# A change to a kernel

A Trainium2 kernel in raw Bass for eight cores. Each change is traced through the code before it is run; then its result is given, and at the end why.

## The inputs

From the reference program:

~~~python
kernel_name = 'mk_dlrm_tower_d1_rec_r8_d5b4e5'
~~~

The reference program's inputs, by name, type and shape, before any split over the cores:

~~~text
dense_ctx: float32 [2048, 16]
ids: int32 [2048, 32]
tbl_0: float32 [1000, 32]
tbl_1: float32 [1000, 32]
tbl_2: float32 [1000, 32]
tbl_3: float32 [125000, 32]
tbl_4: float32 [1000, 32]
tbl_5: float32 [125000, 32]
tbl_6: float32 [1000, 32]
tbl_7: float32 [12500, 32]
tbl_8: float32 [1000, 32]
tbl_9: float32 [125000, 32]
tbl_10: float32 [12500, 32]
tbl_11: float32 [12500, 32]
tbl_12: float32 [125000, 32]
tbl_13: float32 [1000, 32]
tbl_14: float32 [12500, 32]
tbl_15: float32 [125000, 32]
tbl_16: float32 [125000, 32]
tbl_17: float32 [12500, 32]
tbl_18: float32 [1250, 32]
tbl_19: float32 [125000, 32]
tbl_20: float32 [1250, 32]
tbl_21: float32 [12500, 32]
tbl_22: float32 [12500, 32]
tbl_23: float32 [1000, 32]
tbl_24: float32 [1250, 32]
tbl_25: float32 [1250, 32]
tbl_26: float32 [1000, 32]
tbl_27: float32 [1250, 32]
tbl_28: float32 [1000, 32]
tbl_29: float32 [1000, 32]
tbl_30: float32 [1250, 32]
tbl_31: float32 [1000, 32]
W_top1: float32 [145, 512]
b_top1: float32 [512]
W_top2: float32 [512, 256]
b_top2: float32 [256]
W_top3: float32 [256, 1]
L0_rec_W0: float32 [128, 1024]
L0_rec_b0: float32 [128]
L0_rec_W1: float32 [128, 2048]
L0_rec_b1: float32 [128]
L0_rec_W2: float32 [1, 2048]
L0_rec_b2: float32 [1]
~~~

## The kernel

This version passes the check below. Parts that the changes do not touch are left out, as marked.

~~~python
import numpy as np
import concourse.bass as bass
from concourse import mybir
from contextlib import ExitStack
F32 = mybir.dt.float32
F32R = mybir.dt.float32r
I32 = mybir.dt.int32
ALU = mybir.AluOpType
ACT = mybir.ActivationFunctionType
AX = mybir.AxisListType
CORES = 8
B, F, D = 2048 // CORES, 32, 32
O = 128
H = O // 2
DENSE, HID1, HID2 = 16, 512, 256
T = 512
SB = T // D
NQ = B // SB
QUAD = 4
NK = NQ // QUAD
REP = 128 // F
ROT_PAIRS = F // REP // 2
GATHERS = SB * F // 128
SHIFT_S, SHIFT_HALF = 4, F // 2
SHIFT0 = [t % 4 + SHIFT_HALF * (t // 4) for t in range(2 * ROT_PAIRS)]
ROT = 2 * ROT_PAIRS
W0_TILES, W1_TILES, W2_TILES = 4, 16, QUAD
W1_SPLIT = W1_TILES // 2 + 2
AHEAD = 2
PICKED = [None, 0, 1, ROT // 2, 2, 3]
PICKS = len(PICKED)
W = GATHERS * D
LAYER1 = [("L1", u, half, 0) for u in range(ROT_PAIRS) for half in range(2)]
STREAM = LAYER1[0:4] + [("L0", 0, 0, 2)] + LAYER1[4:6] + [("L0", 1, 0, 2)] + LAYER1[6:8]
FIRST_STREAMS = {0: LAYER1[0:6] + [("L0", 0, 0, 1), ("L0", 1, 0, 1)] + LAYER1[6:8],
                 1: (LAYER1[0:2] + [("L0", 0, 0, 1), ("L0", 1, 0, 1)] + LAYER1[2:6] + [("L0", 0, 0, 2)] + LAYER1[6:8]
                     + [("L0", 1, 0, 2)])}
def forms_of(entry):
    kind, u, half, _ = entry
    return "split" if kind == "L1" and half == 1 and u >= 1 else "whole"
P_RING, PART_RING = 8, 4
X_RING, XG_RING, XQ_RING, XREP_RING, DIRECT_RING = 3, 4, 3, 2, 3
LOW_BACK = 2
AT_Z0, AT_Z1 = 3, 6
AT_H1LO, AT_DIRECT = 7, 7
AT_V, AT_LAST_V = 7, 6
LAST_Z2_BY_ACT, LAST_Z2_BY_DVE = (0, 1), (2, 3)
AT_X_MAIN = {(0, 7): 1, (1, 4): 2, (1, 11): 3, **{(q, 9): q + AHEAD for q in range(2, NQ - AHEAD)}}
FIRST_Z0 = {0: 8, 1: 5}
Z2_PRODUCT, Z2_SUM, Z2_OUT = (1, 3), (1, 5), (1, 6)
WARM_UP, WARM_KEEP = 9, 1
W1_PARTS, W2_PARTS = (0, 1), (0, 7)
TOP_LOAD_STEP = 2
XS_AT = {0: [3], 1: [6], 3: [8], 4: [9], 5: [10, 11], 6: [12], 7: [13], 8: [14], 9: [15]}
XS_LATE = {0: [4, 5], 1: [7]}
XQ_AT = {1: [0, 1, 2, 3, 4, 5], 2: [6, 7], 4: [8], 5: [9], 6: [10, 11], 7: [12], 8: [13], 9: [14], 10: [15]}
def gather_after(q, g):
    if q < QUAD:
        return None if q < 3 else 1 + g // 2
    n = (q - QUAD) * GATHERS + g
    return 2 + 7 * n // 8 if q < 2 * QUAD else 20 + 2 * (n - QUAD * GATHERS)
LAST_DENSE = (NQ - 1, 6)
TO_HID1, TO_HID2, TO_Y = [(13, 9), (14, 1), (14, 2), (14, 3)], (15, 3), (15, 5)
HID1_OUT, HID2_OUT, Y_OUT = {(14, 3): (0, 1), (14, 7): (2, 3)}, (15, 6), (15, 7)
MLP_BLOCKS = [(0, 3 * QUAD * SB), (3 * QUAD * SB, B)]
class Slot:
    def __init__(self, entry, step, at):
        self.kind, self.u, self.half, ahead = entry
        self.split = forms_of(entry) == "split"
        self.step, self.at = step, at
        self.q = step + ahead
def all_slots():
    slots = [Slot(e, -1, u) for u, e in enumerate([("L0", 0, 0, 1), ("L0", 1, 0, 1)])]
    for q in range(NQ):
        stream = FIRST_STREAMS.get(q, STREAM if q + AHEAD < NQ else LAYER1)
        slots += [Slot(e, q, at) for at, e in enumerate(stream)]
    part = 0
    for n, x in enumerate(slots):
        x.n = n + 1
        part += x.split
        x.part = part
    return slots
SLOTS = all_slots()
STEPS = {q: [x for x in SLOTS if x.step == q] for q in range(-1, NQ)}
PARTS = [x for x in SLOTS if x.split]
FIRST_L1 = next(x.n for x in SLOTS if x.kind == "L1")
def slot_of(kind, q, u, half=0):
    return next(x for x in SLOTS if (x.kind, x.q, x.u, x.half) == (kind, q, u, half))
def last_of(kind, q):
    return [x for x in SLOTS if (x.kind, x.q) == (kind, q)][-1]
def windows(xs, q, first, rows):
    return bass.AP(tensor=xs.tensor, offset=xs.offset + (2 * F * q + first) * T,
                   ap=[[T, F], [SHIFT_S * T, REP], [1, rows * T]])
def scratch_rows(xs, q, n):
    return bass.AP(tensor=xs.tensor, offset=xs.offset + 2 * F * q * T + GATHERS * D * n,
                   ap=[[T, F], [F * T, 2], [1, GATHERS * D]])
def px_unit(q):
    return q if q < QUAD else QUAD - 1 + q // QUAD
def last_chunk(unit):
    return unit if unit < QUAD else QUAD * (unit - QUAD + 2) - 1
PX_AT = {(0, 6): 1, (1, 2): 2, (1, 9): 3, **{(QUAD * k - AHEAD, 8): QUAD - 1 + k for k in range(1, NK)}}
def build(nc, table, ids, dense_ctx, w0_d, w0x_d, w1_d, w2_d, bias_d, ones_d, pick_d,
          W_top1, b_top1, W_top2, b_top2, W_top3, out):
    ctx = ExitStack()
    with ctx:
        def sb(name, shape, dt=F32):
            return ctx.enter_context(nc.sbuf_tensor(name, shape, dt))
        def ps(name, shape):
            return ctx.enter_context(nc.psum_tensor(name, shape, F32))
        def sem(name):
            return ctx.enter_context(nc.semaphore(name))
        xs = nc.dram_tensor("x_scratch", (NQ, 2 * F, T), F32).ap()
        ids_t = sb("ids_t", [128, NQ * GATHERS + 1], I32)
        idx, base = ids_t[:, 0:NQ * GATHERS], ids_t[:, NQ * GATHERS:NQ * GATHERS + 1]
        XG = sb("XG", [128, XG_RING, GATHERS * D])
# ... lines 116 to 118 left out
        hT_rows = sb("hT_rows", [128, T])
        hT = hT_rows[0:H, :]
        hrep = sb("hrep", [128, 2, 2, T])
        P = sb("P", [128, P_RING, 2, T])
        Phi, Plo = sb("Phi", [128, PART_RING, 2, T], F32R), sb("Plo", [128, PART_RING, 2, T], F32R)
        PX = sb("PX", [128, T])
# ... lines 125 to 128 left out
        Qp = sb("Qp", [128, T])
        ones = sb("ones", [128, QUAD])
        z2m = sb("z2m", [128, NK, QUAD, SB // REP, REP])
        feat = sb("feat", [128, B])
        w0x = sb("w0x", [128, 2, 4, 128])
        w0x_sum, w0x_low = sb("w0x_sum", [128, 4, 128]), sb("w0x_low", [128, 2, 128])
        W0xhi, W0xmix = sb("W0xhi", [128, 4, 128], F32R), sb("W0xmix", [128, 2, 128], F32R)
# ... lines 136 to 138 left out
        W2hi, W2lo = sb("W2hi", [128, W2_TILES, 128], F32R), sb("W2lo", [128, W2_TILES, 128], F32R)
        bias = sb("bias", [128, 3])
        b0t, b1t, b2t = (bias[:, n:n + 1] for n in range(3))
        W2f = sb("W2f", [H, 128])
        wt1, wtz = sb("wt1", [128, HID1]), sb("wtz", [128, HID1])
        wtd, denseT = hT_rows[H:H + DENSE, 0:HID1], h1f_rows[H:H + DENSE, 0:B]
        wt2, wt3 = sb("wt2", [128, HID1 // 128, HID2]), sb("wt3", [128, HID2 // 128, 1])
        bt1, bt2 = sb("bt1", [128, HID1 // 128]), sb("bt2", [128, HID2 // 128])
        hid1, hid2 = sb("hid1", [128, HID1 // 128, B]), sb("hid2", [128, HID2 // 128, B])
        y = xrep[0:1, 0, 0:B]
        w0a, w0b = (hid1[:, 2 * n:2 * n + 2, :].rearrange("p k n -> p (k n)").rearrange("p (t n) -> p t n", n=128)
                    for n in range(2))
        w2 = hid2[:, :, :].rearrange("p k n -> p (k n)").rearrange("p (t n) -> p t n", n=128)
        pick = P[:, P_RING - 1, :, :].rearrange("p t n -> p (t n)").rearrange("p (k n) -> p k n", n=128)
        pz0, picked_banks = ps("pz0", [128, 2, T]), ps("picked_banks", [128, 6, T])
        pz1, pV, pM = (picked_banks[:, 2 * n:2 * n + 2, :] for n in range(3))
        def by_blocks(a):
            return a.rearrange("p (n c) -> p n c", n=REP)
        def piece(k, n):
            if k < QUAD:
                return picked_banks[:, n, W * k:W * k + W]
            return picked_banks[:, QUAD + n // 2, 2 * W * (n % 2) + W * (k - QUAD):2 * W * (n % 2) + W * (k - QUAD) + W]
        second_banks = picked_banks[:, QUAD:6, :].rearrange("p b (n t c) -> p (b n) t c", n=2, c=W)
        def picked(k):
            return picked_banks[:, 0:REP, W * k:W * k + W] if k < QUAD else second_banks[:, :, k - QUAD, :]
        picked_pair = picked_banks[:, 0:REP, W:3 * W].rearrange("p n (t c) -> p t n c", c=W)
        def copy_of(k):
            return by_blocks(xrep[:, 0, :] if k == 0 else xrot[:, 0, PICKED[k], :])
        idx_loaded, idx_ready = sem("idx_loaded"), sem("idx_ready")
        w0_loaded, w0x_loaded, w2_loaded, bias_loaded = (sem("w0_loaded"), sem("w0x_loaded"), sem("w2_loaded"),
                                                         sem("bias_loaded"))
        top_loaded, w1f_loaded = sem("top_loaded"), sem("w1f_loaded")
        w2f_loaded, pick_loaded = sem("w2f_loaded"), sem("pick_loaded")
        pick_done, pick_first, copied = sem("pick_done"), sem("pick_first"), sem("copied")
        h_spread, warm_zero = sem("h_spread"), sem("warm_zero")
        w0_sum, w_hi, w_low_rows, w_lo, z2m_zero = (sem("w0_sum"), sem("w_hi"), sem("w_low_rows"), sem("w_lo"),
                                                    sem("z2m_zero"))
        xg_gathered = [sem(f"xg_gathered{r}") for r in range(XG_RING)]
        xs_written = [sem(f"xs_written{r}") for r in range(XG_RING)]
        xq_loaded = [sem(f"xq_loaded{r}") for r in range(XQ_RING)]
        xqrot_loaded = sem("xqrot_loaded")
        xrep_loaded = [sem(f"xrep_loaded{r}") for r in range(XREP_RING)]
        early_loaded = [sem(f"early_loaded{r}") for r in range(X_RING)]
        across_loaded = {q: sem(f"across_loaded{q}") for q in (1, 2)}
        late_loaded = [sem(f"late_loaded{r}") for r in range(X_RING)]
        h_made = sem("h_made")
        h_loaded = [sem(f"h_loaded{r}") for r in range(2)]
        made = sem("made")
        hi_ready, lo_ready, main_done = sem("hi_ready"), sem("lo_ready"), sem("main_done")
        px_made, pxhi_ready, pxlo_ready = sem("px_made"), sem("pxhi_ready"), sem("pxlo_ready")
        z0_done, z0_read, z1_read = sem("z0_done"), sem("z0_read"), sem("z1_read")
        h1_ready, h1lo_ready, direct_used = sem("h1_ready"), sem("h1lo_ready"), sem("direct_used")
        v_done, q_done, ones_loaded = sem("v_done"), sem("q_done"), sem("ones_loaded")
        z2_sum, z2_ready = sem("z2_sum"), sem("z2_ready")
        hid1_done, hid1_act = sem("hid1_done"), sem("hid1_act")
        hid2_done, hid2_act = sem("hid2_done"), sem("hid2_act")
        y_done, y_copied, stored = sem("y_done"), sem("y_copied"), sem("stored")
        TOP_LOADS = 8
        def gathered(q):
            return xg_gathered[q % XG_RING], 16 * GATHERS * (q // XG_RING + 1)
        def written(q):
            return xs_written[q % XG_RING], 16 * REP * (q // XG_RING + 1)
        def write_scratch(engine, q, parts):
            engine.wait_ge(*gathered(q))
            for n in parts:
                engine.dma_start(scratch_rows(xs, q, n), XG[F * n:F * n + F, q % XG_RING, :].unsqueeze(1)
                                 .broadcast_to([F, 2, GATHERS * D])).then_inc(xs_written[q % XG_RING], 16)
        def turn(q, ring):
            return 16 * (q // ring + 1)
        def turn_past_first(q, ring):
            return 16 * ((q + ring - 1) // ring)
        def z2_of(rows, k):
            return pV[rows, k % 2, 0:SB // REP * QUAD].rearrange("p (n c) -> p c n", c=QUAD)
        def hid1_psum(blk, m):
            first, end = MLP_BLOCKS[blk]
            n = end - first
            if blk == 0:
                return pM[:, m // 2, n * (m % 2):n * (m % 2) + n]
            return pM[:, m, 0:n] if m < 2 else pz0[:, m % 2, 0:n]
        def hid2_psum(blk, m):
            first, end = MLP_BLOCKS[blk]
            return (pz1 if blk else pM)[:, m, 0:end - first]
        block = ctx.enter_context(nc.Block())
        @block.sync
        def _(sp):
            def load_xrep(q):
                if q >= XREP_RING:
                    sp.wait_ge(made, last_of("L0", q - XREP_RING).n)
                    if q - XREP_RING < QUAD:
                        sp.wait_ge(px_made, q - XREP_RING + 1)
                sp.wait_ge(*written(q))
                sp.dma_start(xrep[:, q % XREP_RING, :], xs[q, 0:F, :].unsqueeze(1).broadcast_to([F, REP, T])
                             ).then_inc(xrep_loaded[q % XREP_RING], 16)
            def load_early(q):
                if q >= X_RING:
                    sp.wait_ge(made, slot_of("L1", q - X_RING, 1, 1).n)
                sp.wait_ge(*written(q))
                sp.dma_start(xrot[:, q % X_RING, 0:ROT // 2, :].rearrange("p r t -> p (r t)"),
                             windows(xs, q, SHIFT0[0], ROT // 2)).then_inc(early_loaded[q % X_RING], 16)
            def load_across(q):
                sp.wait_ge(*written(q))
                sp.dma_start(xrot[:, q % X_RING, ROT // 2, :], windows(xs, q, SHIFT0[ROT // 2], 1)).then_inc(across_loaded[q], 16)
            def load_late(q):
                if q >= X_RING:
                    sp.wait_ge(made, last_of("L1", q - X_RING).n)
                    if q - X_RING < QUAD:
                        sp.wait_ge(px_made, q - X_RING + 1)
                sp.wait_ge(*written(q))
                first = ROT // 2 + (q < X_RING)
                sp.dma_start(xrot[:, q % X_RING, first:ROT, :].rearrange("p r t -> p (r t)"),
                             windows(xs, q, SHIFT0[first], ROT - first)).then_inc(late_loaded[q % X_RING], 16)
            def load_xq(q):
                k, c = divmod(q, QUAD)
                rows = slice(F * c, F * c + F)
                if k >= XQ_RING:
                    sp.wait_ge(q_done, k - XQ_RING + 1)
                sp.wait_ge(*written(q))
                sp.dma_start(XQ[rows, k % XQ_RING, :], xs[q, 0:F, :]).then_inc(xq_loaded[k % XQ_RING], 16)
                if k >= 1:
                    if k >= 2:
                        sp.wait_ge(px_made, QUAD + k - 1)
                    sp.dma_start(XQrot[rows, :], xs[q, F // 2:F // 2 + F, :]).then_inc(xqrot_loaded, 16)
            def load_top(n):
                to, of = [(wt1[:, :], W_top1[0:128, :]),
                          (wtz[:, :], W_top1[128:129, :].broadcast_to([128, HID1])),
                          (wtd, W_top1[129:129 + DENSE, :]),
                          (denseT, dense_ctx),
                          (wt2[:, :, :], W_top2.rearrange("(k p) n -> p k n", p=128)),
                          (wt3[:, :, :], W_top3.rearrange("(k p) n -> p k n", p=128)),
                          (bt1[:, :], b_top1.rearrange("(m p) -> p m", p=128)),
                          (bt2[:, :], b_top2.rearrange("(m p) -> p m", p=128))][n]
                sp.dma_start(to, of, allow_slow_non_contiguous=True).then_inc(top_loaded, 16)
            sp.dma_start(ids_t[:, :], ids).then_inc(idx_loaded, 16)
            sp.wait_ge(idx_loaded, 16)
            sp.dma_start(P[:, P_RING - 1, :, :].rearrange("p t n -> p (t n)"), pick_d).then_inc(pick_loaded, 16)
            write_scratch(sp, 0, range(REP))
            sp.dma_start(W1f[:, :, :], w1_d).then_inc(w1f_loaded, 16)
            load_late(0)
            write_scratch(sp, 1, range(REP))
            load_xrep(1)
            load_early(1)
            load_across(1)
            write_scratch(sp, 2, range(REP))
            load_xrep(2)
# ... lines 283 to 300 left out
            for blk, (first, end) in enumerate(MLP_BLOCKS):
                sp.wait_ge(y_copied, blk + 1)
                sp.dma_start(out[first:end, :].rearrange("n o -> o n"), y[:, first:end]).then_inc(stored, 16)
            sp.wait_ge(stored, 16 * len(MLP_BLOCKS))
        @block.gpsimd
        def _(pool):
            def gather(q, g):
                if q == 1 and g == 0:
                    pool.wait_ge(pick_done, 3)
                if q >= XG_RING and g == 0:
                    pool.wait_ge(*written(q - XG_RING))
                after = gather_after(q, g)
                if after is not None:
                    pool.wait_ge(made, after)
                n = q * GATHERS + g
                nc.gpsimd.indirect_dma_start(XG[:, q % XG_RING, D * g:D * g + D], None, table,
                                             bass.IndirectOffsetOnAxis(ap=idx[:, n:n + 1], axis=0)
                                             ).then_inc(xg_gathered[q % XG_RING], 16)
# ... lines 319 to 323 left out
        def _(dve):
            def product(x):
                ring = x.n - 1
                if ring >= P_RING:
                    before = SLOTS[ring - P_RING]
                    if before.split:
                        dve.wait_ge(lo_ready, before.part)
                    else:
                        dve.wait_ge(main_done, before.n)
                pair = xrot[:, x.q % X_RING, 2 * x.u:2 * x.u + 2, :]
                if 2 * x.u >= ROT // 2:
                    dve.wait_ge(late_loaded[x.q % X_RING], turn(x.q, X_RING))
                    if x.q in across_loaded:
                        dve.wait_ge(across_loaded[x.q], 16)
                if x.q == 0:
                    dve.wait_ge(copied, PICKS if x.kind == "L1" else (1, 3)[x.u])
                elif 2 * x.u < ROT // 2:
                    dve.wait_ge(early_loaded[x.q % X_RING], turn_past_first(x.q, X_RING))
                if x.kind == "L1" and x.q == 0:
                    dve.wait_ge(h_spread, x.half + 1)
                    other = pV[:, x.half, :]
                elif x.kind == "L1":
                    dve.wait_ge(h_loaded[x.q % 2], 2 * turn_past_first(x.q, 2))
                    other = hrep[:, x.q % 2, x.half, :]
                else:
                    other = xrep[:, x.q % XREP_RING, :]
                    if x.q == 0:
                        if x.u == 0:
                            pair = picked_pair
                            other = by_blocks(other).unsqueeze(1).broadcast_to([128, 2, REP, W])
                            nc.vector.tensor_tensor(P[:, ring % P_RING, :, :].rearrange("p t (n c) -> p t n c", n=REP),
                                                    pair, other, ALU.mult).then_inc(made, 1)
                            return
                    else:
                        dve.wait_ge(xrep_loaded[x.q % XREP_RING], turn_past_first(x.q, XREP_RING))
                nc.vector.tensor_tensor(P[:, ring % P_RING, :, :], pair,
                                        other.unsqueeze(1).broadcast_to([128, 2, T]), ALU.mult).then_inc(made, 1)
            def low_part(x):
                if not x.split:
                    return
                dve.wait_ge(hi_ready, x.part)
                whole = P[:, (x.n - 1) % P_RING, :, :]
                r = (x.part - 1) % PART_RING
                nc.vector.tensor_tensor(Plo[:, r, :, :], whole, Phi[:, r, :, :].bitcast(F32),
                                        ALU.subtract).then_inc(lo_ready, 1)
            def px_product(unit):
                if unit >= 1:
                    dve.wait_ge(pxlo_ready, unit)
                if unit < QUAD:
# ... lines 373 to 379 left out
                    else:
                        dve.wait_ge(late_loaded[unit % X_RING], turn(unit, X_RING))
                    dve.wait_ge(xrep_loaded[unit % XREP_RING], turn_past_first(unit, XREP_RING))
                    one = xrep[:, unit % XREP_RING, :]
                    other = xrot[:, unit % X_RING, ROT // 2, :]
                else:
                    k = unit - QUAD + 1
                    dve.wait_ge(xqrot_loaded, 16 * QUAD * k)
                    dve.wait_ge(xq_loaded[k % XQ_RING], QUAD * turn(k, XQ_RING))
                    one, other = XQ[:, k % XQ_RING, :], XQrot[:, :]
                nc.vector.tensor_tensor(PX[:, :], one, other, ALU.mult).then_inc(px_made, 1)
            def px_low(unit):
                dve.wait_ge(pxhi_ready, unit + 1)
                nc.vector.tensor_tensor(PXlo[:, unit % 2, :], PX[:, :], PXhi[:, unit % 2, :].bitcast(F32),
                                        ALU.subtract).then_inc(pxlo_ready, 1)
            def h1_low(q):
                dve.wait_ge(h1_ready, q + 1)
                nc.vector.tensor_tensor(h1[H:128, :], h1f, h1[0:H, :].bitcast(F32),
                                        ALU.subtract).then_inc(h1lo_ready, 1)
            def direct_sum(q):
                dve.wait_ge(z0_read, q + 1)
                dve.wait_ge(z1_read, q + 1)
                nc.vector.tensor_reduce(feat[:, SB * q:SB * q + SB],
                                        direct[:, q % DIRECT_RING, :].rearrange("p (b d) -> p b d", d=D),
                                        AX.X, ALU.add).then_inc(direct_used, 1)
            def z2_product(k):
                if k >= 1:
                    dve.wait_ge(z2_sum, k)
                dve.wait_ge(v_done, QUAD * (k + 1))
                dve.wait_ge(xq_loaded[k % XQ_RING], QUAD * turn(k, XQ_RING))
                nc.vector.tensor_tensor(Qp[:, :], pV[:, k % 2, :], XQ[:, k % XQ_RING, :], ALU.mult).then_inc(q_done, 1)
            nc.vector.memset(Qp[:, :], 0.0).then_inc(warm_zero, 1)
            dve.wait_ge(idx_loaded, 16)
# ... lines 413 to 415 left out
            dve.wait_ge(w0x_loaded, 16)
            nc.vector.tensor_tensor(w0x_sum[:, :, :], w0x[:, 0, :, :], w0x[:, 1, :, :], ALU.add).then_inc(w0_sum, 1)
            nc.vector.memset(z2m[:, :, :, :, :], 0.0).then_inc(z2m_zero, 1)
            dve.wait_ge(w_hi, 1)
# ... lines 420 to 428 left out
            def w1_low():
                dve.wait_ge(w_hi, 2)
                dve.wait_ge(w1f_loaded, 16)
                nc.vector.tensor_tensor(W1lo[:, :, :], W1f[:, W1_SPLIT:W1_TILES, :], W1hi[:, :, :].bitcast(F32),
                                        ALU.subtract).then_inc(w_lo, 1)
            def w2_low():
                dve.wait_ge(w_hi, 3)
                dve.wait_ge(w2_loaded, 16)
                nc.vector.tensor_tensor(W2lo[:, :, :], w2, W2hi[:, :, :].bitcast(F32), ALU.subtract).then_inc(w_lo, 1)
            order = [x for q in range(NQ) for x in STEPS[q]]
            behind = [None] * LOW_BACK + order
            for q in range(NQ):
                for x in STEPS[q]:
# ... lines 442 to 453 left out
                    if q >= 1 and x.at == AT_H1LO:
                        h1_low(q - 1)
                    if q >= 1 and x.at == AT_DIRECT:
                        direct_sum(q - 1)
                    if q >= QUAD and (q % QUAD, x.at) == Z2_PRODUCT:
                        z2_product(q // QUAD - 1)
            for x in order[-LOW_BACK:]:
# ... lines 461 to 469 left out
        def _(act):
            def high_part(x):
                if not x.split:
                    return
                if x.part > PART_RING:
                    act.wait_ge(main_done, PARTS[x.part - 1 - PART_RING].n)
                act.wait_ge(made, x.n)
                whole = P[:, (x.n - 1) % P_RING, :, :]
                nc.scalar.copy(Phi[:, (x.part - 1) % PART_RING, :, :], whole).then_inc(hi_ready, 1)
            def px_high(unit):
                act.wait_ge(px_made, unit + 1)
                if unit >= 2:
                    act.wait_ge(z0_done, last_chunk(unit - 2) + 1)
                nc.scalar.copy(PXhi[:, unit % 2, :], PX[:, :]).then_inc(pxhi_ready, 1)
            def z0_out(q):
                act.wait_ge(z0_done, q + 1)
                if q == 1:
                    act.wait_ge(h_spread, 2)
                elif q >= 2:
                    act.wait_ge(h_loaded[(q - 1) % 2], 2 * turn_past_first(q - 1, 2))
                nc.scalar.activation(hT, pz0[0:H, q % 2, :], ACT.Relu,
                                     bias=b0t[0:H, :]).then_inc(h_made, 1)
                if q >= DIRECT_RING:
                    act.wait_ge(direct_used, q - DIRECT_RING + 1)
                nc.scalar.activation(direct[0:H, q % DIRECT_RING, :], pz0[H:128, q % 2, :], ACT.Relu,
                                     bias=b0t[H:128, :]).then_inc(z0_read, 1)
            def spread_h(q):
                act.wait_ge(h_made, q + 1)
                if q >= 2:
                    act.wait_ge(made, last_of("L1", q - 2).n)
                for half in range(2):
                    act.dma_start(hrep[:, q % 2, half, :], hT[F * half:F * half + F, :].unsqueeze(1)
                                  .broadcast_to([F, REP, T])).then_inc(h_loaded[q % 2], 16)
            def z1_out(q):
                act.wait_ge(main_done, last_of("L1", q).n)
                z = pz1[:, q % 2, :]
                if q >= 1:
                    act.wait_ge(v_done, q)
                if q + 1 < NQ:
                    nc.scalar.activation(h1[0:H, :], z[0:H, :], ACT.Relu, bias=b1t[0:H, :])
                nc.scalar.activation(h1f, z[0:H, :], ACT.Relu, bias=b1t[0:H, :]).then_inc(h1_ready, 1)
                nc.scalar.activation(direct[H:128, q % DIRECT_RING, :], z[H:128, :], ACT.Relu,
                                     bias=b1t[H:128, :]).then_inc(z1_read, 1)
            def z2_out(k, parts=range(REP)):
                act.wait_ge(z2_sum, k + 1)
                if k == 0:
                    act.wait_ge(z2m_zero, 1)
                for b in parts:
                    rows = slice(D * b, D * b + D)
                    nc.scalar.activation(z2m[rows, k, :, :, b], z2_of(rows, k), ACT.Relu,
                                         bias=b2t[rows, :]).then_inc(z2_ready, 1)
            act.wait_ge(idx_loaded, 16)
            act.dma_start(hid1[:, :, :].rearrange("p k n -> p (k n)"), w0_d).then_inc(w0_loaded, 16)
            act.dma_start(w0x[:, :, :, :].rearrange("p k t n -> p (k t n)"), w0x_d).then_inc(w0x_loaded, 16)
            act.dma_start(bias[:, :], bias_d).then_inc(bias_loaded, 16)
            act.wait_ge(w0_sum, 2)
            nc.scalar.copy(W0xhi[:, :, :], w0x_sum[:, :, :]).then_inc(w_hi, 1)
            act.wait_ge(pick_done, 1)
            nc.scalar.copy(copy_of(0), picked(0)).then_inc(copied, 1)
            act.wait_ge(pick_done, 3)
            for k in (4, 5):
                nc.scalar.copy(copy_of(k), picked(k)).then_inc(copied, 1)
            px_high(0)
            for k in (1, 2, 3):
                nc.scalar.copy(copy_of(k), picked(k)).then_inc(copied, 1)
# ... lines 535 to 537 left out
            nc.scalar.copy(W1hi[:, :, :], W1f[:, W1_SPLIT:W1_TILES, :]).then_inc(w_hi, 1)
            act.dma_start(w2, w2_d).then_inc(w2_loaded, 16)
            act.dma_start(W2f[:, :], w2_d[0:H, W2_TILES - 1, :]).then_inc(w2f_loaded, 16)
            act.dma_start(ones[:, :], ones_d).then_inc(ones_loaded, 16)
            def w2_high():
                act.wait_ge(w2_loaded, 16)
                nc.scalar.copy(W2hi[:, :, :], w2).then_inc(w_hi, 1)
            def hid1_out(blk, parts=range(HID1 // 128)):
                first, end = MLP_BLOCKS[blk]
                for m in parts:
                    act.wait_ge(hid1_done, 4 * blk + (2 * (m // 2) + 2 if blk == 0 else m + 1))
                    nc.scalar.activation(hid1[:, m, first:end], hid1_psum(blk, m), ACT.Relu,
                                         bias=bt1[:, m:m + 1]).then_inc(hid1_act, 1)
            def hid2_out(blk):
                first, end = MLP_BLOCKS[blk]
                for m in range(HID2 // 128):
                    act.wait_ge(hid2_done, 2 * blk + m + 1)
                    nc.scalar.activation(hid2[:, m, first:end], hid2_psum(blk, m), ACT.Relu,
                                         bias=bt2[:, m:m + 1]).then_inc(hid2_act, 1)
            def y_out(blk):
                first, end = MLP_BLOCKS[blk]
                act.wait_ge(y_done, blk + 1)
                nc.scalar.copy(y[:, first:end], pM[0:1, 0, 0:end - first]).then_inc(y_copied, 1)
            for q in range(NQ):
                for x in STEPS[q]:
                    high_part(x)
                    if (q, x.at) == W2_PARTS:
                        w2_high()
                    if (q, x.at) in PX_AT:
                        px_high(PX_AT[q, x.at])
                    if q < NQ - 1 and x.at == FIRST_Z0.get(q, AT_Z0):
                        z0_out(q + 1)
                        spread_h(q + 1)
                    if q >= 1 and x.at == AT_Z1:
                        z1_out(q - 1)
                    if q >= QUAD and (q % QUAD, x.at) == Z2_OUT:
                        z2_out(q // QUAD - 1)
                    if (q, x.at) in HID1_OUT:
                        act.wait_ge(top_loaded, 16 * TOP_LOADS)
                        hid1_out(0, HID1_OUT[q, x.at])
                    if (q, x.at) == HID2_OUT:
                        hid2_out(0)
# ... lines 580 to 585 left out
            y_out(1)
        @block.tensor
        def _(pe):
            def main(x):
                if x.kind == "L0":
                    acc, full_w = pz0[:, x.q % 2, :], W0f[:, 2 * x.u:2 * x.u + 2, :]
                    opens, closes = x.u == 0, False
                    if opens and x.q >= 2:
                        pe.wait_ge(z0_read, x.q - 1)
                else:
                    first = W1_TILES // 2 * x.half + 2 * x.u
                    acc, full_w = pz1[:, x.q % 2, :], W1f[:, first:first + 2, :]
                    split = slice(first - W1_SPLIT, first - W1_SPLIT + 2)
                    opens, closes = (x.u, x.half) == (0, 0), x is last_of("L1", x.q)
                    if opens and x.q >= 2:
                        pe.wait_ge(z1_read, x.q - 1)
                    if x.n == FIRST_L1:
                        pe.wait_ge(w1f_loaded, 16)
                if x.split:
                    r = (x.part - 1) % PART_RING
                    if x.part == 1:
                        pe.wait_ge(w_lo, 2)
                    hi_w, lo_w = W1hi[:, split, :], W1lo[:, split, :]
                    pe.wait_ge(hi_ready, x.part)
                    for t in range(2):
                        nc.tensor.matmul(acc, lo_w[:, t, :], Phi[:, r, t, :], start=opens and t == 0, stop=False)
                        nc.tensor.matmul(acc, hi_w[:, t, :], Phi[:, r, t, :], start=False, stop=False)
                    pe.wait_ge(lo_ready, x.part)
                    for t in range(2):
                        last = nc.tensor.matmul(acc, hi_w[:, t, :], Plo[:, r, t, :], start=False,
                                                stop=closes and t == 1)
                else:
                    pe.wait_ge(made, x.n)
                    for t in range(2):
                        last = nc.tensor.matmul(acc, full_w[:, t, :], P[:, (x.n - 1) % P_RING, t, :],
                                                start=opens and t == 0, stop=closes and t == 1)
                last.then_inc(main_done, 1)
            def x_main(q):
                pe.wait_ge(pxlo_ready, px_unit(q) + 1)
                acc, r = pz0[:, q % 2, :], px_unit(q) % 2
                rows, n = (slice(0, 128), 0) if q < QUAD else (slice(F * (q % QUAD), F * (q % QUAD) + F), 1)
                nc.tensor.matmul(acc, W0xmix[rows, n, :], PXhi[rows, r, :], start=False, stop=False)
                nc.tensor.matmul(acc, W0xhi[rows, n, :], PXlo[rows, r, :], start=False, stop=True).then_inc(z0_done, 1)
            def layer2(q):
                c, k = q % QUAD, q // QUAD
                if q + 1 == NQ:
                    pe.wait_ge(w2f_loaded, 16)
                    pe.wait_ge(h1_ready, NQ)
                    nc.tensor.matmul(pV[:, k % 2, :], W2f[:, :], h1f, start=False, stop=True).then_inc(v_done, 1)
                    return
                pe.wait_ge(h1lo_ready, q + 1)
# ... lines 637 to 641 left out
            def layer2_sum(k):
                if k == 0:
                    pe.wait_ge(ones_loaded, 16)
                pe.wait_ge(q_done, k + 1)
                for n in range(SB // REP):
                    last = nc.tensor.matmul(pV[:, k % 2, QUAD * n:QUAD * n + QUAD], Qp[:, 128 * n:128 * n + 128],
                                            ones[:, :], start=True, stop=True)
                last.then_inc(z2_sum, 1)
            def to_hid1(blk, part=0):
                first, end = MLP_BLOCKS[blk]
                quads = slice(first // (QUAD * SB), end // (QUAD * SB))
                z2 = z2m[:, quads, :, :, :].rearrange("p k c n b -> p (k c n b)")
                def dense(m):
                    nc.tensor.matmul(hid1_psum(blk, m), wtd[:, 128 * m:128 * m + 128], denseT[:, first:end],
                                     start=True, stop=False)
                def features(m):
                    nc.tensor.matmul(hid1_psum(blk, m), wt1[:, 128 * m:128 * m + 128], feat[:, first:end],
                                     start=False, stop=False)
                def layer2_sums(m):
                    nc.tensor.matmul(hid1_psum(blk, m), wtz[:, 128 * m:128 * m + 128], z2,
                                     start=False, stop=True).then_inc(hid1_done, 1)
                pe.wait_ge(top_loaded, 16 * TOP_LOADS)
                if blk == 0:
# ... lines 665 to 680 left out
            def last_dense():
                first, end = MLP_BLOCKS[1]
                pe.wait_ge(z0_read, NQ)
                pe.wait_ge(y_copied, 1)
                for m in range(HID1 // 128):
                    nc.tensor.matmul(hid1_psum(1, m), wtd[:, 128 * m:128 * m + 128], denseT[:, first:end],
                                     start=True, stop=False)
            def to_hid2(blk):
                first, end = MLP_BLOCKS[blk]
                if blk == 1:
                    pe.wait_ge(z1_read, NQ)
                for k in range(HID1 // 128):
                    pe.wait_ge(hid1_act, 4 if blk == 0 else 4 + k + 1)
                    for m in range(HID2 // 128):
                        last = nc.tensor.matmul(hid2_psum(blk, m), wt2[:, k, 128 * m:128 * m + 128],
                                                hid1[:, k, first:end], start=k == 0, stop=k == 3)
                        if k == 3:
                            last.then_inc(hid2_done, 1)
            def to_y(blk):
                first, end = MLP_BLOCKS[blk]
                for k in range(HID2 // 128):
                    pe.wait_ge(hid2_act, 2 * blk + (k + 1 if blk else 2))
                    last = nc.tensor.matmul(pM[0:1, 0, 0:end - first], wt3[:, k, :], hid2[:, k, first:end],
                                            start=k == 0, stop=k == 1)
                last.then_inc(y_done, 1)
            def keep_warm(count):
                for n in range(count):
                    nc.tensor.matmul(pz0[:, 1, :], Qp[:, 0:128], Qp[:, :], start=True, stop=True)
            pe.wait_ge(warm_zero, 1)
            keep_warm(WARM_UP)
            pe.wait_ge(pick_loaded, 16)
            pe.wait_ge(*gathered(0))
            def pick_one(k, n):
                rows = slice(F * n, F * n + F)
                return nc.tensor.matmul(piece(k, n), pick[rows, k, :], XG[rows, 0, :], start=True, stop=True)
            for k in range(QUAD):
                for n in range(REP):
# ... lines 718 to 723 left out
                    pick_one(QUAD, n)
                    pick_one(QUAD + 1, n).then_inc(pick_done if first else pick_first, 1)
            pe.wait_ge(w0_sum, 1)
            for x in STEPS[-1]:
                main(x)
            pe.wait_ge(w_lo, 1)
            x_main(0)
            keep_warm(WARM_KEEP)
            pe.wait_ge(copied, PICKS)
            pe.wait_ge(h_made, 1)
            for half in range(2):
                nc.tensor.matmul(pV[:, half, :], pick[0:H, PICKS + half, :], hT, start=True, stop=True).then_inc(h_spread, 1)
            for q in range(NQ):
                for x in STEPS[q]:
                    main(x)
                    if (q, x.at) in AT_X_MAIN:
                        x_main(AT_X_MAIN[q, x.at])
                    if q >= 1 and x.at == (AT_V if q < NQ - 1 else AT_LAST_V):
                        if q == 1:
                            pe.wait_ge(w_lo, 3)
                        layer2(q - 1)
                    if (q, x.at) == LAST_DENSE:
                        last_dense()
                    if q >= QUAD and (q % QUAD, x.at) == Z2_SUM:
                        layer2_sum(q // QUAD - 1)
                    if (q, x.at) in TO_HID1:
                        to_hid1(0, TO_HID1.index((q, x.at)))
# ... lines 751 to 757 left out
def rotations():
    i, s = np.divmod(np.arange(128), REP)
    return (i[:, None] + np.array(SHIFT0)[None, :] + SHIFT_S * s[:, None]) % F
def laid_out(inputs):
    W0 = np.asarray(inputs["L0_rec_W0"]).reshape(O, F, F)
    W1 = np.asarray(inputs["L0_rec_W1"]).reshape(O, H, F)
    W2 = np.asarray(inputs["L0_rec_W2"]).reshape(H, F)
    i, m = np.arange(128)[:, None] // REP, rotations()
    w0a = W0[:, i, m[:, :W0_TILES]].transpose(1, 2, 0)
    w0b = W0[:, m[:, :W0_TILES], i].transpose(1, 2, 0).copy()
    w0b[::REP, 0, :] = 0
    f, across = np.arange(F), (np.arange(F) + F // 2) % F
    pair = W0[:, f, across].T
    w0x = np.zeros((2, 4, 128, O), W0.dtype)
    for term, rows in enumerate((pair[:F // 2], pair[F // 2:])):
        for half in range(2):
            w0x[term, 2 * half, 128 // 2 * half:128 // 2 * (half + 1):REP] = rows
            for c in range(QUAD):
                w0x[term, 2 * half + 1, F * c + F // 2 * half:F * c + F // 2 * (half + 1)] = rows
    w1 = np.concatenate([W1[:, i + F * half, m].transpose(1, 2, 0) for half in range(2)], axis=1)
    pick = np.zeros((128, PICKS + 2, 128), np.float32)
    for k in range(PICKS):
        of = np.arange(128) // REP if k == 0 else m[:, PICKED[k]]
        for n in range(REP):
            pick[F * n + of, k, np.arange(128)] = 1
    for half in range(2):
        pick[F * half + np.arange(128) // REP, PICKS + half, np.arange(128)] = 1
    w2 = np.zeros((128, W2_TILES, 128), W2.dtype)
    for c in range(QUAD):
        w2[:, c, F * c:F * c + F] = np.concatenate([W2, W2])
    tables = [np.asarray(inputs[f"tbl_{n}"]) for n in range(F)]
    first_row = np.cumsum([0] + [t.shape[0] for t in tables[:-1]])
    shared = {"table": np.concatenate(tables), "w1": w1, "w2": w2,
              "w0": np.concatenate([w0a, w0b], axis=1).reshape(128, -1), "w0x": w0x.transpose(2, 0, 1, 3).reshape(128, -1),
              "pick": pick.reshape(128, -1), "ones": np.kron(np.eye(QUAD, dtype=np.float32), np.ones((F, 1), np.float32)),
              "bias": np.stack([np.broadcast_to(np.asarray(inputs["L0_rec_b" + n]), 128) for n in "012"], axis=1)}
    for name in ("W_top1", "b_top1", "W_top2", "b_top2", "W_top3"):
        shared[name] = np.asarray(inputs[name])
    shared = {name: np.ascontiguousarray(a) for name, a in shared.items()}
    ids = np.asarray(inputs["ids"]).reshape(CORES, B, F)
    ids = ids.reshape(CORES, NQ, REP, GATHERS, F).transpose(0, 2, 4, 1, 3).reshape(CORES, 128, -1)
    base = np.broadcast_to(np.tile(first_row, REP).astype(ids.dtype)[:, None], (CORES, 128, 1))
    ids = np.concatenate([ids, base], axis=2)
    dense = np.asarray(inputs["dense_ctx"]).reshape(CORES, B, DENSE).transpose(0, 2, 1)
    own = [{"ids": np.ascontiguousarray(ids[c]), "dense": np.ascontiguousarray(dense[c])} for c in range(CORES)]
    return shared, own
def kernel(**inputs):
    import concourse.bacc as bacc
    from concourse.bass_utils import run_bass_kernel_spmd
    shared, own = laid_out(inputs)
    nc = bacc.Bacc("TRN2", target_bir_lowering=False, num_devices=CORES)
    d = {name: nc.dram_tensor("in_" + name, a.shape, mybir.dt.from_np(a.dtype), kind="ExternalInput").ap()
         for name, a in {**shared, **own[0]}.items()}
    out = nc.dram_tensor("y_out", (B, 1), F32, kind="ExternalOutput").ap()
    build(nc, d["table"], d["ids"], d["dense"], d["w0"], d["w0x"], d["w1"], d["w2"], d["bias"], d["ones"], d["pick"],
          d["W_top1"], d["b_top1"], d["W_top2"], d["b_top2"], d["W_top3"], out)
    maps = [{"in_" + name: a for name, a in {**shared, **mine}.items()} for mine in own]
    r = run_bass_kernel_spmd(nc, maps, core_ids=list(range(CORES)))
    return np.concatenate([core["y_out"] for core in r.results])
~~~

## The check

Each version is built for the chip and then run in the instruction-level simulator with its race detector on. The run must end, and the outputs must be finite and agree with the reference within bounds. A version can fail by a data race, a semaphore race, a deadlock, NaN or inf, wrong values, a read of memory that it has not written, or a refusal by the build. The simulator fills memory that was never written with NaN and refuses most reads of bytes that still belong to an earlier tile.

## Change 1, to the kernel above

~~~diff
--- before.py
+++ after.py
@@ -47,6 +47,7 @@
 LAST_Z2_BY_ACT, LAST_Z2_BY_DVE = (0, 1), (2, 3)
 AT_X_MAIN = {(0, 7): 1, (1, 4): 2, (1, 11): 3, **{(q, 9): q + AHEAD for q in range(2, NQ - AHEAD)}}
 FIRST_Z0 = {0: 8, 1: 5}
+AT_SPREAD = (0, 9)
 Z2_PRODUCT, Z2_SUM, Z2_OUT = (1, 3), (1, 5), (1, 6)
 WARM_UP, WARM_KEEP = 9, 1
 W1_PARTS, W2_PARTS = (0, 1), (0, 7)
@@ -99,7 +100,7 @@
 def last_chunk(unit):
     return unit if unit < QUAD else QUAD * (unit - QUAD + 2) - 1
 PX_AT = {(0, 6): 1, (1, 2): 2, (1, 9): 3, **{(QUAD * k - AHEAD, 8): QUAD - 1 + k for k in range(1, NK)}}
-def build(nc, table, ids, dense_ctx, w0_d, w0x_d, w1_d, w2_d, bias_d, ones_d, pick_d,
+def build(nc, table, ids, dense_ctx, w0_d, w0x_d, w1_d, w2_d, bias_d, ones_d, pick_d, spread_d,
           W_top1, b_top1, W_top2, b_top2, W_top3, out):
     ctx = ExitStack()
     with ctx:
@@ -146,12 +147,15 @@
         bt1, bt2 = sb("bt1", [128, HID1 // 128]), sb("bt2", [128, HID2 // 128])
         hid1, hid2 = sb("hid1", [128, HID1 // 128, B]), sb("hid2", [128, HID2 // 128, B])
         y = xrep[0:1, 0, 0:B]
+        spread = feat[0:H, :].rearrange("p (k n) -> p k n", n=128)
         w0a, w0b = (hid1[:, 2 * n:2 * n + 2, :].rearrange("p k n -> p (k n)").rearrange("p (t n) -> p t n", n=128)
                     for n in range(2))
         w2 = hid2[:, :, :].rearrange("p k n -> p (k n)").rearrange("p (t n) -> p t n", n=128)
-        pick = P[:, P_RING - 1, :, :].rearrange("p t n -> p (t n)").rearrange("p (k n) -> p k n", n=128)
+        pick_flat = P[:, P_RING - 1, :, :].rearrange("p t n -> p (t n)")[:, 0:PICKS * 128]
+        pick = pick_flat.rearrange("p (k n) -> p k n", n=128)
         pz0, picked_banks = ps("pz0", [128, 2, T]), ps("picked_banks", [128, 6, T])
         pz1, pV, pM = (picked_banks[:, 2 * n:2 * n + 2, :] for n in range(3))
+        spread_banks = pV, pM
         def by_blocks(a):
             return a.rearrange("p (n c) -> p n c", n=REP)
         def piece(k, n):
@@ -169,6 +173,7 @@
                                                          sem("bias_loaded"))
         top_loaded, w1f_loaded = sem("top_loaded"), sem("w1f_loaded")
         w2f_loaded, pick_loaded = sem("w2f_loaded"), sem("pick_loaded")
+        spread_loaded = sem("spread_loaded")
         pick_done, pick_first, copied = sem("pick_done"), sem("pick_first"), sem("copied")
         h_spread, warm_zero = sem("h_spread"), sem("warm_zero")
         w0_sum, w_hi, w_low_rows, w_lo, z2m_zero = (sem("w0_sum"), sem("w_hi"), sem("w_low_rows"), sem("w_lo"),
@@ -270,7 +275,7 @@
                 sp.dma_start(to, of, allow_slow_non_contiguous=True).then_inc(top_loaded, 16)
             sp.dma_start(ids_t[:, :], ids).then_inc(idx_loaded, 16)
             sp.wait_ge(idx_loaded, 16)
-            sp.dma_start(P[:, P_RING - 1, :, :].rearrange("p t n -> p (t n)"), pick_d).then_inc(pick_loaded, 16)
+            sp.dma_start(pick_flat, pick_d).then_inc(pick_loaded, 16)
             write_scratch(sp, 0, range(REP))
             sp.dma_start(W1f[:, :, :], w1_d).then_inc(w1f_loaded, 16)
             load_late(0)
@@ -339,11 +344,11 @@
                     dve.wait_ge(copied, PICKS if x.kind == "L1" else (1, 3)[x.u])
                 elif 2 * x.u < ROT // 2:
                     dve.wait_ge(early_loaded[x.q % X_RING], turn_past_first(x.q, X_RING))
-                if x.kind == "L1" and x.q == 0:
-                    dve.wait_ge(h_spread, x.half + 1)
-                    other = pV[:, x.half, :]
+                if x.kind == "L1" and x.q < len(spread_banks):
+                    dve.wait_ge(h_spread, 2 * x.q + x.half + 1)
+                    other = spread_banks[x.q][:, x.half, :]
                 elif x.kind == "L1":
-                    dve.wait_ge(h_loaded[x.q % 2], 2 * turn_past_first(x.q, 2))
+                    dve.wait_ge(h_loaded[x.q % 2], 32 * (x.q // 2))
                     other = hrep[:, x.q % 2, x.half, :]
                 else:
                     other = xrep[:, x.q % XREP_RING, :]
@@ -399,6 +404,8 @@
             def direct_sum(q):
                 dve.wait_ge(z0_read, q + 1)
                 dve.wait_ge(z1_read, q + 1)
+                if q == 0:
+                    dve.wait_ge(h_spread, 2 * len(spread_banks))
                 nc.vector.tensor_reduce(feat[:, SB * q:SB * q + SB],
                                         direct[:, q % DIRECT_RING, :].rearrange("p (b d) -> p b d", d=D),
                                         AX.X, ALU.add).then_inc(direct_used, 1)
@@ -483,10 +490,10 @@
                 nc.scalar.copy(PXhi[:, unit % 2, :], PX[:, :]).then_inc(pxhi_ready, 1)
             def z0_out(q):
                 act.wait_ge(z0_done, q + 1)
-                if q == 1:
-                    act.wait_ge(h_spread, 2)
-                elif q >= 2:
-                    act.wait_ge(h_loaded[(q - 1) % 2], 2 * turn_past_first(q - 1, 2))
+                if 1 <= q <= len(spread_banks):
+                    act.wait_ge(h_spread, 2 * q)
+                elif q >= 1:
+                    act.wait_ge(h_loaded[(q - 1) % 2], 32 * ((q - 1) // 2))
                 nc.scalar.activation(hT, pz0[0:H, q % 2, :], ACT.Relu,
                                      bias=b0t[0:H, :]).then_inc(h_made, 1)
                 if q >= DIRECT_RING:
@@ -495,7 +502,7 @@
                                      bias=b0t[H:128, :]).then_inc(z0_read, 1)
             def spread_h(q):
                 act.wait_ge(h_made, q + 1)
-                if q >= 2:
+                if q >= 4:
                     act.wait_ge(made, last_of("L1", q - 2).n)
                 for half in range(2):
                     act.dma_start(hrep[:, q % 2, half, :], hT[F * half:F * half + F, :].unsqueeze(1)
@@ -522,6 +529,7 @@
             act.dma_start(hid1[:, :, :].rearrange("p k n -> p (k n)"), w0_d).then_inc(w0_loaded, 16)
             act.dma_start(w0x[:, :, :, :].rearrange("p k t n -> p (k t n)"), w0x_d).then_inc(w0x_loaded, 16)
             act.dma_start(bias[:, :], bias_d).then_inc(bias_loaded, 16)
+            act.dma_start(feat[0:H, :], spread_d).then_inc(spread_loaded, 16)
             act.wait_ge(w0_sum, 2)
             nc.scalar.copy(W0xhi[:, :, :], w0x_sum[:, :, :]).then_inc(w_hi, 1)
             act.wait_ge(pick_done, 1)
@@ -567,7 +575,8 @@
                         px_high(PX_AT[q, x.at])
                     if q < NQ - 1 and x.at == FIRST_Z0.get(q, AT_Z0):
                         z0_out(q + 1)
-                        spread_h(q + 1)
+                        if q + 1 >= len(spread_banks):
+                            spread_h(q + 1)
                     if q >= 1 and x.at == AT_Z1:
                         z1_out(q - 1)
                     if q >= QUAD and (q % QUAD, x.at) == Z2_OUT:
@@ -730,14 +739,20 @@
             x_main(0)
             keep_warm(WARM_KEEP)
             pe.wait_ge(copied, PICKS)
-            pe.wait_ge(h_made, 1)
-            for half in range(2):
-                nc.tensor.matmul(pV[:, half, :], pick[0:H, PICKS + half, :], hT, start=True, stop=True).then_inc(h_spread, 1)
+            pe.wait_ge(spread_loaded, 16)
+            def spread_rows(q):
+                pe.wait_ge(h_made, q + 1)
+                for half in range(2):
+                    nc.tensor.matmul(spread_banks[q][:, half, :], spread[:, half, :], hT,
+                                     start=True, stop=True).then_inc(h_spread, 1)
+            spread_rows(0)
             for q in range(NQ):
                 for x in STEPS[q]:
                     main(x)
                     if (q, x.at) in AT_X_MAIN:
                         x_main(AT_X_MAIN[q, x.at])
+                    if (q, x.at) == AT_SPREAD:
+                        spread_rows(1)
                     if q >= 1 and x.at == (AT_V if q < NQ - 1 else AT_LAST_V):
                         if q == 1:
                             pe.wait_ge(w_lo, 3)
@@ -775,13 +790,14 @@
             for c in range(QUAD):
                 w0x[term, 2 * half + 1, F * c + F // 2 * half:F * c + F // 2 * (half + 1)] = rows
     w1 = np.concatenate([W1[:, i + F * half, m].transpose(1, 2, 0) for half in range(2)], axis=1)
-    pick = np.zeros((128, PICKS + 2, 128), np.float32)
+    pick = np.zeros((128, PICKS, 128), np.float32)
     for k in range(PICKS):
         of = np.arange(128) // REP if k == 0 else m[:, PICKED[k]]
         for n in range(REP):
             pick[F * n + of, k, np.arange(128)] = 1
+    spread = np.zeros((H, 2, 128), np.float32)
     for half in range(2):
-        pick[F * half + np.arange(128) // REP, PICKS + half, np.arange(128)] = 1
+        spread[F * half + np.arange(128) // REP, half, np.arange(128)] = 1
     w2 = np.zeros((128, W2_TILES, 128), W2.dtype)
     for c in range(QUAD):
         w2[:, c, F * c:F * c + F] = np.concatenate([W2, W2])
@@ -789,7 +805,7 @@
     first_row = np.cumsum([0] + [t.shape[0] for t in tables[:-1]])
     shared = {"table": np.concatenate(tables), "w1": w1, "w2": w2,
               "w0": np.concatenate([w0a, w0b], axis=1).reshape(128, -1), "w0x": w0x.transpose(2, 0, 1, 3).reshape(128, -1),
-              "pick": pick.reshape(128, -1), "ones": np.kron(np.eye(QUAD, dtype=np.float32), np.ones((F, 1), np.float32)),
+              "pick": pick.reshape(128, -1), "spread": spread.reshape(H, -1), "ones": np.kron(np.eye(QUAD, dtype=np.float32), np.ones((F, 1), np.float32)),
               "bias": np.stack([np.broadcast_to(np.asarray(inputs["L0_rec_b" + n]), 128) for n in "012"], axis=1)}
     for name in ("W_top1", "b_top1", "W_top2", "b_top2", "W_top3"):
         shared[name] = np.asarray(inputs[name])
@@ -809,7 +825,7 @@
     d = {name: nc.dram_tensor("in_" + name, a.shape, mybir.dt.from_np(a.dtype), kind="ExternalInput").ap()
          for name, a in {**shared, **own[0]}.items()}
     out = nc.dram_tensor("y_out", (B, 1), F32, kind="ExternalOutput").ap()
-    build(nc, d["table"], d["ids"], d["dense"], d["w0"], d["w0x"], d["w1"], d["w2"], d["bias"], d["ones"], d["pick"],
+    build(nc, d["table"], d["ids"], d["dense"], d["w0"], d["w0x"], d["w1"], d["w2"], d["bias"], d["ones"], d["pick"], d["spread"],
           d["W_top1"], d["b_top1"], d["W_top2"], d["b_top2"], d["W_top3"], out)
     maps = [{"in_" + name: a for name, a in {**shared, **mine}.items()} for mine in own]
     r = run_bass_kernel_spmd(nc, maps, core_ids=list(range(CORES)))
~~~

### Trace

1. The diff, in order.
- `AT_SPREAD = (0, 9)` is a new PE position. `build` gains `spread_d`.
- `spread` views `feat[0:H, :]` as [64, 2, 128]. `pick_flat` is now 768 columns of P ring slot 7.
- `spread_banks = pV, pM`: PSUM pairs 2-3 and 4-5 of `picked_banks`. Semaphore `spread_loaded` is new.
- SP loads `pick_flat`.
- DVE `product`: L1 of q = 0 and 1 waits for `h_spread` and reads PSUM; later q waits for `h_loaded` at `32 * (x.q // 2)`.
- `direct_sum(0)` gains a wait for `h_spread` 4.
- ACT `z0_out` gets new counts, and the `made` wait of `spread_h` now starts at q >= 4; ACT loads `feat[0:H, :]`; `spread_h(1)` is dropped.
- PE: `spread_rows(0)` before the loop, `spread_rows(1)` at (0, 9).
- Host: `pick` has 6 planes, `spread` is a new input, and the call passes it.

2. Shapes. B = 256, H = 64, so `feat[0:64, :]` is 64 by 256 and splits into two planes of 128. The host array is (64, 256). `pick` is 128 by 6*128 = 768, equal to `pick_flat`. The matmul takes `spread[:, half, :]` of K = 64, M = 128 and `hT` of K = 64, N = 512, into one 2 KiB bank. Both operands start at partition 0. These are legal, and no SBUF tensor is added.

3. Who writes `spread` before it is read? ACT's DMA raises `spread_loaded` to 16, and PE has `pe.wait_ge(spread_loaded, 16)` before `spread_rows(0)`. Nothing printed writes `feat` before `direct_sum(0)`, and that now waits for `h_spread` 4, after all four reading matmuls. That closes the overlay of `feat`.

4. Are the P slot holding `pick` and banks 4-5 free? PE waits for `copied` 6, so ACT has copied every picked piece out of them before `spread_rows`. The P slot is overwritten by product n = 8, at (0, 5), an L1 of q = 0, whose own wait is `copied` at PICKS; the picking matmuls precede those copies. No race shows here.

5. The later counts. For q = 2, `h_loaded[0]` must be 32: `spread_h(2)` is the first on that semaphore, two DMAs of 16. For q = 3, `h_loaded[1]` 32*1 = 32: `spread_h(3)` is first there. For q = 15: 32*7 = 224, and q = 3, 5, ..., 15 are 7 trips. `spread_h(2)` and `spread_h(3)` are the first writes of `hrep`, so dropping their `made` wait until q >= 4 loses nothing. `z0_out` at q = 1 waits for 2, at q = 2 for 4, at q = 3 for `h_loaded[0]` 32. The counts fit.

6. Slot numbers near `AT_SPREAD`. ROT_PAIRS = 32 // 4 // 2 = 4, so LAYER1 has eight entries. Two prologue slots take n = 1, 2. Step 0 is `LAYER1[0:6]`, two L0, `LAYER1[6:8]`, ten slots, at = 0 to 9, n = 3 to 12. Slot (0, 9) is `("L1", 3, 1, 0)`, and `kind == "L1" and half == 1 and u >= 1` makes it split. Splits in step 0 are at = 3 (u1), at = 5 (u2), at = 9 (u3), so (0, 9) has part 3. Step 1 starts with `LAYER1[0:2]`; slot (1, 0) is n = 13, L1, q = 1, half 0.

7. PE at (0, 9). The loop runs `main(x)` first, and only then `if (q, x.at) == AT_SPREAD: spread_rows(1)`. In `main` for the split slot stand `pe.wait_ge(hi_ready, x.part)` and `pe.wait_ge(lo_ready, x.part)`, both at 3. ACT gives `hi_ready` 3 at (0, 9), after `z0_out(1)` at (0, 8). That one waits for `z0_done` 2, from `x_main(1)` at PE (0, 7), and for `h_spread` 2, from `spread_rows(0)`. So `h_made` 2 and `hi_ready` 3 arrive. What remains is `lo_ready` 3.

8. When does DVE issue `low_part` of (0, 9)? `behind = [None] * LOW_BACK + order` with LOW_BACK = 2, and the tail `for x in order[-LOW_BACK:]` covers the last two slots. So the low part lags the product by two slots: (0, 9) is index 9 of `order`, and its low part belongs to index 11, slot (1, 1). The lines that call `product` and `low_part` are left out, but the padding and the tail loop fix the lag at two. Whichever call stands first inside one trip, index 10 has its product before the low part of index 9.

9. What does the product of (1, 0), index 10, now wait for? `x.q < len(spread_banks)` holds, 1 < 2, so the wait is `dve.wait_ge(h_spread, 2 * x.q + x.half + 1)`, that is 3. `h_spread` 1 and 2 come from `spread_rows(0)`. The third increment comes only from `spread_rows(1)`, behind `main` of (0, 9) on PE.

10. The circle, then. DVE at (1, 0) waits for `h_spread` 3. PE waits for `lo_ready` 3 before it can issue `spread_rows(1)`. `lo_ready` 3 comes from DVE's `low_part` at (1, 1), after the blocked product. Each engine takes its own instructions in order at these waits: VectorE is a strict FIFO queue in the Trainium skill's TensorE page, and PE's only reordering there pulls weight loads ahead, while matmuls keep program order. Could anything else raise either count? `lo_ready` is incremented only in `low_part` and `h_spread` only in `spread_rows`. Neither has another source.

11. Did the code before have the same circle? There, slot (1, 0) waited for `h_loaded[1]`, filled by ACT's DMA after `z0_out(1)` at (0, 8). ACT does not wait for `lo_ready` 3 there, so it was open. The new PE position creates the dependence.

12. Remaining places: `hT` rewritten by `z0_out(2)` waits for `h_spread` 4, which never comes either. pM in `hid1_psum` is used from step 13 on, far later.

13. Weighing. No race, uninitialised read or illegal operand was found ahead of slot (1, 0). The stall of step 10 follows from program order alone, so it holds on every schedule; only the left-out DVE loop body leaves a small doubt. The forecast is that DVE and PE stop at the boundary of steps 0 and 1, waiting for each other for ever.

Verdict before the run: it deadlocks (chance of passing: 4 in 100).

### Result

The version deadlocked.

~~~text
DeadlockException: Deadlock detected!
simulate(): machine quiescent with 34 timeline(s) still parked — deadlock:
  Core 0: PE waits for DVE, DVE waits for PE.
  Core 0: PE is stuck at I-2049 (Matmult, kernel.py:624): lo_ready (Sem148) is 2 and must be >= 3. DVE I-694 (TensorTensor, kernel.py:372) would add 1, but comes 3 instructions after I-688, where DVE is stuck; 45 more instructions would add to it.
  Core 0: DVE is stuck at I-688 (TensorTen
~~~

## Trying a fix

Step 10 found this circle. The message's PE stop is `lo_ready` 2 where 3 is needed, in `main` of (0, 9); DVE I-694 would supply it, six instructions after the blocked I-688, which is the product waiting for `h_spread` 3. The message is cut there.

~~~diff
--- before.py
+++ after.py
@@ -48,5 +48,5 @@
 AT_X_MAIN = {(0, 7): 1, (1, 4): 2, (1, 11): 3, **{(q, 9): q + AHEAD for q in range(2, NQ - AHEAD)}}
 FIRST_Z0 = {0: 8, 1: 5}
-AT_SPREAD = (0, 9)
+AT_SPREAD = (0, 8)
 Z2_PRODUCT, Z2_SUM, Z2_OUT = (1, 3), (1, 5), (1, 6)
 WARM_UP, WARM_KEEP = 9, 1
~~~

At (0, 8), `main` is whole and needs only `made` 11. `spread_rows(1)` then needs `h_made` 2, which rests on `z0_done` 2 from (0, 7) and `h_spread` 2, with no wait for `lo_ready` 3. DVE can pass (1, 0) and supply that count. All totals and buffers stay the same. The remaining risk is a fault in left-out lines that the deadlock hid, perhaps a reader of banks 4-5 or `feat`. Chance of passing: 91 in 100.

The patched version passed the check.

The run confirms that the circle is gone and that nothing it hid fails this check; the patched version was not run on a chip. The patch cures the fault, adds no wait and keeps all of the change; it gives up only the position after (0, 9). The text before the patch says "six instructions after the blocked I-688"; that subtracts labels, and the message counts 3. The forecast's fear about left-out readers of banks 4-5 or `feat` was a guess, and no fault showed there.

## Why change 1 failed

The rule comes from program order in the code: an engine must not stand at a wait whose increment another engine issues only after a wait whose own increment the first engine issues only once it is past its wait. Before the change, (1, 0) waited for `h_loaded[1]`, filled by ACT's DMAs after `z0_out(1)`, so nothing it needed stood behind the split slot on PE. A chip would hang too, since semaphore waits that cannot be met are a hang.

The trace in hindsight. The forecast was right. Steps 8 to 10 decided it, and the recount of slots and parts agrees with them. Step 8 rested on left-out lines for the calls of `product` and `low_part`; the message supports its reading, since DVE stops 3 instructions short of the increment. The pass of the patched version bears out steps 3 to 5 in the simulator.

To carry over. When a product's operand moves from one engine's DMA to a matmul placed in the PE stream, check that no wait PE meets before that matmul needs an increment which DVE issues only after that product, counting the low part's lag in slots.
